# A change to a kernel

A Trainium2 kernel in raw Bass. Each change is traced through the code before it is run; then its result is given, and at the end why.

## The inputs

The reference program's inputs, by name, type and shape:

~~~text
x: float32 [16, 224, 512]
ctx_1024: float32 [16, 750, 512]
ctxb_2048x32: float32 [16, 750, 32]
g_xattn: float32 [1]
g_ffn: float32 [1]
L0_xattn_Wq: float32 [512, 512]
L0_xattn_bq: float32 [512]
L0_xattn_Wk: float32 [512, 512]
L0_xattn_bk: float32 [512]
L0_xattn_Wv: float32 [512, 512]
L0_xattn_bv: float32 [512]
L0_xattn_Wo: float32 [512, 512]
L0_xattn_bo: float32 [512]
L0_ffn_router_w: float32 [512, 16]
L0_ffn_wg_r: float32 [16, 512, 128]
L0_ffn_wu_r: float32 [16, 512, 128]
L0_ffn_wd_r: float32 [16, 128, 512]
L0_ffn_wg_s: float32 [2, 512, 256]
L0_ffn_wu_s: float32 [2, 512, 256]
L0_ffn_wd_s: float32 [2, 256, 512]
~~~

## The kernel

This version passes the check below. Parts that the changes do not touch are left out, as marked.

~~~python
from contextlib import ExitStack
import concourse.bass as bass
from concourse import mybir
F32 = mybir.dt.float32
F32R = mybir.dt.float32r
BF16 = mybir.dt.bfloat16
I32 = mybir.dt.int32
U32 = mybir.dt.uint32
ACT = mybir.ActivationFunctionType
ALU = mybir.AluOpType
AX = mybir.AxisListType
P = 128
B, L, D = 16, 224, 512
S, NF = 750, 32
H, DH = 16, 32
DC = D // P
HC = H // DC
QT, QW = 2, L // 2
KT, KW = 6, S // 6
# ... lines 20 to 24 left out
HALF_N = (512, S - 512)
HALF_K = (376, S - 376)
# ... lines 27 to 33 left out
BODY = ("V4", "V5", "O0", "SH1", "O1", "XT0", "XT1", "K0a", "Q0", "K0b", "SH2", "Q1", "K1a",
        "K1b", "K2a", "K2b", "K3a", "SH3", "K3b", "YT0", "YT1", "LG", "V0", "V1", "SH0", "V2", "V3")
# ... lines 36 to 42 stand in the diff
BEFORE = len(SETUP) + len(FIRST) - ITEMS
def place(b, name):
    if not isinstance(b, int):
        return BEFORE + BODY.index(name)
    if b < 0:
        return SETUP.index(name)
    if b == 0:
        return len(SETUP) + FIRST.index(name)
    if b < B - 1:
# ... lines 52 to 63 stand in the diff
def attention_phase(nc, x, ctx_t, ctxb, g_xattn, wq, bq, wk, bk, wv, bv, wo, bo, router_w,
                    x1, xn_rows, xn_cols, logits, ws_gu, ws_d, g_ffn, weights, parts, shared,
                    xc, xc_parts, tanh_g2):
    q_dram = nc.dram_tensor("q_parts", (B, DC, HC, 2, DH, L), F32, kind="Internal").ap()
    k_dram = nc.dram_tensor("k_parts", (B, DC, 2, HC, DH, S), F32, kind="Internal").ap()
    energy_dram = nc.dram_tensor("energy", (B, S), F32, kind="Internal").ap()
    gate_dram = nc.dram_tensor("gate", (B, S), F32, kind="Internal").ap()
    SC = MID_S // P
    es = ExitStack()
    with es:
        def sb(name, shape, dt=F32):
            return es.enter_context(nc.sbuf_tensor(name, shape, dt))
        def ps(name, shape):
            return es.enter_context(nc.psum_tensor(name, shape, F32))
# ... lines 78 to 87 stand in the diff
        fresh = sb("fresh", [P, 2, HALF_K[0]])
        k_hi = sb("k_hi", [P, 2, S], F32R)
        k_lo = sb("k_lo", [P, 2, S], F32R)
        with ExitStack() as first_use:
            ctxb_sb = first_use.enter_context(nc.sbuf_tensor("ctxb_sb", [ROWS, B * S * NF // ROWS], F32))
        with ExitStack() as last_use:
            gate_sb = last_use.enter_context(nc.sbuf_tensor("gate_sb", [P, SC, GTOK], F32))
            up_sb = last_use.enter_context(nc.sbuf_tensor("up_sb", [P, SC, GTOK], F32))
            d_raw = last_use.enter_context(nc.sbuf_tensor("d_raw", [P, DC, D], F32))
            last_use.enter_context(nc.sbuf_tensor("two_chunks_end", [P, 2 * HC * S - 2 * SC * GTOK - DC * D], F32))
            hid_hi = last_use.enter_context(nc.sbuf_tensor("hid_hi_l", [P, SC, GTOK], F32R))
            hid_lo = last_use.enter_context(nc.sbuf_tensor("hid_lo_l", [P, SC, GTOK], F32R))
            total = last_use.enter_context(nc.sbuf_tensor("total_in_last", [QW, GT, D], F32))
        k_stack = sb("k_stack", [P, H, S], F32R)
# ... lines 102 to 114 left out
        gate_b = sb("gate_b", [P, S])
# ... lines 116 to 138 left out
        proj = [ps(f"proj{i}", [P, 512]) for i in range(BANKS)]
# ... lines 140 to 174 left out
        shared_in = sem("shared_in")
        shared_hi = sem("shared_hi")
        shared_lo = sem("shared_lo")
# ... lines 178 to 180 left out
        silu_done = sem("silu_done_l")
# ... lines 182 to 192 left out
        proj_done = [sem(f"proj_done{i}") for i in range(BANKS)]
        proj_read = [sem(f"proj_read{i}") for i in range(BANKS)]
# ... lines 195 to 222 left out
            return b * DC * TICKS + c * TICKS + u
        def phases(b, c, p):
# ... lines 225 to 230 stand in the diff
            return q_hi, q_lo
        flat_p = probs_t[:, :, :, :].rearrange("p r j q -> p (r j q)")
        ENERGY_ROWS = ROWS
        ENERGY_EACH = B * S // ENERGY_ROWS
# ... lines 235 to 243 left out
        def _(sp):
# ... lines 245 to 259 left out
            def load_gate(n):
                sp.dma_start(gate_b[:, :], gate_dram[bass.ds(n, 1), :].broadcast_to([P, S])).then_inc(gate_loaded, 16)
            def store_q(n, i, b):
                sp.wait_ge(proj_read[bank_of(b, f"Q{i}")], turn_of(b, f"Q{i}") + 1)
# ... lines 264 to 267 left out
            def store_k(n, c):
                sp.wait_ge(lo_done, n * KEY_N + KEYS.index(f"K{c}b") + 1)
# ... lines 270 to 288 left out
            def store_x1(m, b):
                wait_both(proj_read[bank_of(b, "O0")], turn_of(b, "O0") + 1,
                          proj_read[bank_of(b, "O1")], turn_of(b, "O1") + 1)
# ... lines 292 to 297 left out
            def store_cols(m, b):
                wait_both(proj_read[bank_of(b, "YT0")], turn_of(b, "YT0") + 1,
                          proj_read[bank_of(b, "YT1")], turn_of(b, "YT1") + 1)
                sp.dma_start(xn_cols[bass.ds(m, 1), :, :, :].rearrange("a p c q -> p (a c) q"), xn_t[:, :, :])\
                    .then_inc(cols_stored, 16)
            def store_logits(m, b):
                sp.wait_ge(proj_read[bank_of(b, "LG")], turn_of(b, "LG") + 1)
# ... lines 305 to 331 left out
            def batch(b, first, last):
                n = b + 1
                if not last:
                    if first:
                        sp.wait_ge(proj_done[bank_of(-1, "XT1")], turn_of(-1, "XT1") + 1)
# ... lines 337 to 344 left out
                        sp.wait_ge(ctx_lo_done[i], B * 2)
                    load_columns(sp, xc, xn_cols, 0, columns_in)
# ... lines 347 to 354 stand in the diff
                    sp.wait_ge(columns_lo, DC)
                    load_columns(sp, xc, xn_cols, 1, columns_in)
# ... lines 357 to 368 left out
                if last:
                    sp.wait_ge(st_done, ticks(b, 2, 0))
                    sp.dma_start(d_raw[:, :, :], ws_d.rearrange("(c p) n -> p c n", p=P)).then_inc(shared_in, 16)
# ... lines 372 to 385 left out
            sp.dma_start(total[:, :, :], x1[0:GTOK, :].rearrange("(t p) d -> p t d", p=QW)).then_inc(shared_in, 16)
# ... lines 387 to 398 left out
        def _(pool):
# ... lines 400 to 410 left out
            def remainder(lo, full, hi):
                return nc.gpsimd.tensor_tensor(lo, full, hi.bitcast(F32), ALU.subtract)
            def norm_factor(p, normalized=None):
# ... lines 414 to 426 left out
                nc.gpsimd.tensor_tensor(neg_mean[:, :], zeros[0:QW, :], neg_mean[:, :], ALU.subtract)\
# ... lines 428 to 515 left out
        def _(act):
            def ctx_high(n, d, b=None):
# ... lines 518 to 520 left out
                elif b is not None:
                    act.wait_ge(proj_done[bank_of(b, "V5")], turn_of(b, "V5") + 1)
                act.activation(ctx_hi[:, d, :], ctx_raw[:, d, :], ACT.Copy).then_inc(ctx_hi_done, 1)
            def query_high(n, i, b):
                bank = bank_of(b, f"Q{i}")
                act.wait_ge(proj_done[bank], turn_of(b, f"Q{i}") + 1)
                if not (isinstance(n, int) and n == 0):
                    act.wait_ge(q_stored, Q_SET * (n * 2 + i))
                for k in range(2):
                    c = 2 * i + k
                    ins = act.activation(query_parts(n, i)[0][:, k, :], proj[bank][:, k * L:(k + 1) * L], ACT.Identity, bias=bq_col[:, c:c + 1])
                ins.then_inc(q_hi_done, 1)
            def key_high(n, name, b):
                s, c, at, w = key_half(name)
                act.wait_ge(proj_read[bank_of(b, name)], turn_of(b, name) + 1)
# ... lines 536 to 539 left out
                act.activation(k_hi[:, c % 2, at:at + w], fresh[:, s % 2, 0:w], ACT.Copy).then_inc(hi_done, 1)
            def copy_values(n, kt, b):
                bank = bank_of(b, f"V{kt}")
                act.wait_ge(proj_done[bank], turn_of(b, f"V{kt}") + 1)
                if not (isinstance(n, int) and n == 0):
                    act.wait_ge(pv_done, phases(n - 1, DC - 1, kt // 2) + 1)
                act.activation(v_sb[0:KW, kt, :], proj[bank][0:KW, :], ACT.Copy).then_inc(proj_read[bank], 1)
            def copy_turned(b, name, t):
                bank = bank_of(b, name)
                act.wait_ge(proj_done[bank], turn_of(b, name) + 1)
                act.activation(xn_t[:, :, t * QW:(t + 1) * QW],
                               proj[bank][:, 0:DC * QW].rearrange("p (c q) -> p c q", c=DC), ACT.Copy)\
                    .then_inc(proj_read[bank], 1)
# ... lines 553 to 567 left out
            def shift_high(b, c, body):
                bank = bank_of(body, f"SH{c}")
                act.wait_ge(proj_done[bank], turn_of(body, f"SH{c}") + 1)
                if not (isinstance(b, int) and b == 0 and c == 0):
                    act.wait_ge(shift_in, SHIFT_SET * (b * DC + c))
                act.activation(shift_rows[:, 0, :], proj[bank][0:HC * QT, 0:QW], ACT.Copy).then_inc(shift_hi_done, 1)
# ... lines 574 to 592 stand in the diff
                act.activation(hid_hi[:, j, :], gate_sb[:, j, :], ACT.Copy).then_inc(hid_hi_done, 1)
            def place_shift(b, c, body):
                act.wait_ge(proj_read[bank_of(body, f"SH{c}")], turn_of(body, f"SH{c}") + 1)
# ... lines 596 to 617 left out
            for d in range(DC):
                act.activation(wv_hi[:, d, :], wv_tmp[:, d, :], ACT.Copy).then_inc(wv_hi_done, 1)
# ... lines 620 to 622 left out
            for d in range(DC):
                act.activation(wk_hi[:, d, :], wk_tmp[:, d, :], ACT.Copy).then_inc(wk_hi_done, 1)
            act.wait_ge(gate_out, 16)
            act.dma_start(gate_b[:, :], gate_dram[0:1, :].broadcast_to([P, S])).then_inc(gate_loaded, 16)
# ... lines 627 to 638 left out
            def batch(b, first, last):
                n = b + 1
                for u in range(TICKS):
                    exponential(b, 0, u)
                    if u == 3:
# ... lines 644 to 651 stand in the diff
                        ctx_high(n, (4, 6, 7, 8).index(u), b)
                    if u == 7:
# ... lines 654 to 656 left out
                for u in range(TICKS):
                    exponential(b, 1, u)
# ... lines 659 to 668 stand in the diff
                        copy_turned(b, f"XT{u}", u)
                    if not last and u == 6:
# ... lines 671 to 679 left out
                    if not first and u in (8, 9):
                        if u == 8:
                            act.wait_ge(x1_stored, b * 16)
# ... lines 683 to 696 stand in the diff
                        key_high(n, "K1a", b)
                    if not last and u == 4:
# ... lines 699 to 706 left out
                        key_high(n, "K2b", b)
                    if not last and u == 10:
# ... lines 709 to 722 stand in the diff
                        copy_values(n, 0, b)
                    if not last and u == 7:
# ... lines 725 to 731 left out
                        copy_values(n, 3, b)
            batch(0, True, False)
# ... lines 734 to 755 stand in the diff
            def link(ins, base=0):
                links[0] += 1
# ... lines 758 to 773 left out
            def result_statistics(body, p, base):
                for t in ("O0", "O1"):
                    dve.wait_ge(proj_read[bank_of(body, t)], turn_of(body, t) + 1)
                norm_statistics(x_res, p, base)
            def copy_logits(b, m):
                bank = bank_of(b, "LG")
                dve.wait_ge(proj_done[bank], turn_of(b, "LG") + 1)
                dve.wait_ge(logits_stored, PRE["logits_stored"] + m * 16)
                nc.vector.tensor_copy(logit_sb[:, :, :].rearrange("p t e -> p (t e)"), proj[bank][0:QW, 0:QT * E_R])\
                    .then_inc(proj_read[bank], 1)
            def add_result(b, t, m):
# ... lines 785 to 787 left out
                dve.wait_ge(proj_done[bank], turn_of(b, name) + 1)
                nc.vector.scalar_tensor_tensor(x_res[:, t, :], proj[bank][0:QW, :], tanh_g[0:QW, :], x_res[:, t, :],
                                               ALU.mult, ALU.add).then_inc(proj_read[bank], 1)
            def ctx_remainder(n, d):
                dve.wait_ge(ctx_hi_done, n * DC + d + 1)
                nc.vector.tensor_tensor(ctx_lo[:, d, :], ctx_raw[:, d, :], ctx_hi[:, d, :].bitcast(F32), ALU.subtract)\
                    .then_inc(ctx_lo_done[d % 2], 1)
# ... lines 795 to 802 stand in the diff
                nc.vector.tensor_tensor(xc_parts[:, 1, d, :], xc[:, d, :], xc_parts[:, 0, d, :].bitcast(F32), ALU.subtract)\
                    .then_inc(columns_lo, 1)
            def hidden(j):
                dve.wait_ge(silu_done, j + 1)
                nc.vector.tensor_tensor(gate_sb[:, j, :], gate_sb[:, j, :], up_sb[:, j, :], ALU.mult).then_inc(hid_done, 1)
            def hidden_low(j):
                dve.wait_ge(hid_hi_done, j + 1)
                nc.vector.tensor_tensor(hid_lo[:, j, :], gate_sb[:, j, :], hid_hi[:, j, :].bitcast(F32), ALU.subtract)\
                    .then_inc(hid_lo_done, 1)
            def query_low(n, i, b):
                bank = bank_of(b, f"Q{i}")
                dve.wait_ge(q_hi_done, n * 2 + i + 1)
                for k in range(2):
                    c = 2 * i + k
                    high, low = query_parts(n, i)
                    ins = nc.vector.scalar_tensor_tensor(low[:, k, :], proj[bank][:, k * L:(k + 1) * L], bq_col[:, c:c + 1],
                                                         high[:, k, :].bitcast(F32), ALU.add, ALU.subtract)
                ins.then_inc(proj_read[bank], 1)
            def gate_keys(n, name, b):
                s, c, at, w = key_half(name)
                bank = bank_of(b, name)
                dve.wait_ge(proj_done[bank], turn_of(b, name) + 1)
# ... lines 825 to 828 left out
                nc.vector.scalar_tensor_tensor(fresh[:, s % 2, 0:w], proj[bank][:, 0:w], bk_col[:, c:c + 1],
                                               gate_b[:, at:at + w], ALU.add, ALU.mult).then_inc(proj_read[bank], 1)
            def maximum(b, h, t):
                dve.wait_ge(scored, pieces(b, h, t) + 1)
                nc.vector.tensor_reduce(neg_max[:, h // HC % 2, h % HC, t:t + 1], score[0:QW, 0:S], axis=AX.X, op=ALU.max,
# ... lines 834 to 839 left out
            def shift_low(b, c, body):
                bank = bank_of(body, f"SH{c}")
                dve.wait_ge(shift_hi_done, b * DC + c + 1)
                nc.vector.tensor_tensor(shift_rows[:, 1, :], proj[bank][0:HC * QT, 0:QW], shift_rows[:, 0, :].bitcast(F32),
                                        ALU.subtract).then_inc(proj_read[bank], 1)
            def normalize_output(b, c, base, body=None):
                dve.wait_ge(summed, b * DC + c + 1)
                if body is not None:
                    dve.wait_ge(proj_done[bank_of(body, "O1")], turn_of(body, "O1") + 1)
# ... lines 849 to 873 left out
            for d in range(DC):
                dve.wait_ge(wv_hi_done, d + 1)
                nc.vector.tensor_tensor(wv_lo[:, d, :], wv_tmp[:, d, :], wv_hi[:, d, :].bitcast(F32), ALU.subtract)\
                    .then_inc(wv_lo_done, 1)
            query_low(0, 1, -1)
            for d in range(DC):
                dve.wait_ge(wk_hi_done, d + 1)
                nc.vector.tensor_tensor(wk_lo[:, d, :], wk_tmp[:, d, :], wk_hi[:, d, :].bitcast(F32), ALU.subtract)\
# ... lines 882 to 906 left out
            def batch(b, first, last):
# ... lines 908 to 936 left out
                    columns_low(0, 2)
                    columns_low(0, 3)
# ... lines 939 to 964 stand in the diff
                    query_low(n, 1, b)
# ... lines 966 to 980 left out
                if last:
                    shared_low(DC)
# ... lines 983 to 985 left out
                else:
                    shared_low(DC + 1)
                next_maximum(b, 17, 1)
                if last:
                    shared_low(DC + 2)
# ... lines 991 to 993 left out
                else:
                    shared_low(DC + 3)
# ... lines 996 to 1015 left out
            links[0] = 0
# ... lines 1017 to 1032 stand in the diff
                                               ALU.mult, ALU.add).then_inc(total_ready, 1)
            copy_logits(B, B - 1)
        @block.tensor
        def _(pe):
            pe.wait_ge(consts, 6)
            def take_proj(b, name):
                if not (isinstance(b, int) and turn_of(b, name) == 0):
                    pe.wait_ge(proj_read[bank_of(b, name)], turn_of(b, name))
                return proj[bank_of(b, name)]
            def turn_x(n, t, b):
                bank = take_proj(b, f"XT{t}")
# ... lines 1044 to 1047 left out
                ins.then_inc(proj_done[bank_of(b, f"XT{t}")], 1)
            def turn_result(m, t, b):
                bank = take_proj(b, f"YT{t}")
# ... lines 1051 to 1054 left out
                ins.then_inc(proj_done[bank_of(b, f"YT{t}")], 1)
            def route(t, b):
                bank = take_proj(b, "LG") if t == 0 else proj[bank_of(b, "LG")]
                pe.wait_ge(proj_read[bank_of(b, f"YT{t}")], turn_of(b, f"YT{t}") + 1)
# ... lines 1059 to 1061 left out
                if t == QT - 1:
                    ins.then_inc(proj_done[bank_of(b, "LG")], 1)
            def project_q(i, b, steps):
                name = f"Q{i}"
                bank = take_proj(b, name) if steps[0] == 0 else proj[bank_of(b, name)]
                if steps[0] == 0 and i == 0:
                    for t in range(QT):
                        pe.wait_ge(proj_read[bank_of(b, f"XT{t}")], turn_of(b, f"XT{t}") + 1)
                for step in range(*steps):
# ... lines 1071 to 1074 left out
                if steps[1] == 2 * DC:
                    ins.then_inc(proj_done[bank_of(b, name)], 1)
            def project_k(n, name, b, chunks):
                _, c, at, w = key_half(name)
                bank = take_proj(b, name) if chunks[0] == 0 else proj[bank_of(b, name)]
# ... lines 1080 to 1085 left out
                if chunks[1] == DC:
                    ins.then_inc(proj_done[bank_of(b, name)], 1)
            def project_v(kt, b, chunks):
                name = f"V{kt}"
                bank = take_proj(b, name) if chunks[0] == 0 else proj[bank_of(b, name)]
# ... lines 1091 to 1096 left out
                if chunks[1] == DC:
                    ins.then_inc(proj_done[bank_of(b, name)], 1)
            def project_out(m, t, b, chunks):
                name = f"O{t}"
                bank = take_proj(b, name) if chunks[0] == 0 else proj[bank_of(b, name)]
# ... lines 1102 to 1106 left out
                if chunks[1] == DC:
                    ins.then_inc(proj_done[bank_of(b, name)], 1)
# ... lines 1109 to 1124 left out
            def turn_shift(b, c, body):
                bank = take_proj(body, f"SH{c}")
                pe.wait_ge(maxed, pieces(b, c * HC + HC, 0))
                nc.tensor.transpose(bank[0:HC * QT, 0:QW], neg_max[:, c % 2, :, :].rearrange("q j t -> q (j t)"),
                                    ident[0:QW, 0:QW]).then_inc(proj_done[bank_of(body, f"SH{c}")], 1)
# ... lines 1130 to 1140 left out
            def attend(b, c, p):
# ... lines 1142 to 1145 left out
                for k in range(2):
                    kt = 2 * p + k
                    for j in range(HC):
                        at = (c * HC + j) * DH
                        ins = nc.tensor.matmul(pv[j * DH:(j + 1) * DH, 0:L], v_sb[0:KW, kt, at:at + DH],
                                               probs_t[0:KW, (c * PHASES + p) % 2, j, k * L:(k + 1) * L],
# ... lines 1152 to 1158 stand in the diff
                    if name == "G0":
                        pe.wait_ge(columns_lo, d + 1)
                        pe.wait_ge(shared_lo, d + 1)
                    for n, (wp, part) in enumerate((("gu_hi", 0), ("gu_hi", 1), ("gu_lo", 0))):
# ... lines 1163 to 1169 stand in the diff
                    pe.wait_ge(exped, ticks(B - 1, 3, TICKS))
                    pe.wait_ge(maxed, pieces(B, 0, 0))
                    pe.wait_ge(shared_lo, 2 * DC)
                for t in range(GT):
                    for n, (hp, wp) in enumerate(((hid_hi, "d_hi"), (hid_hi, "d_lo"), (hid_lo, "d_hi"))):
                        ins = nc.tensor.matmul(down_bank[t][0:QW, :], hp[:, j, t * QW:(t + 1) * QW], shared[wp][:, j, :],
# ... lines 1176 to 1231 left out
            def batch(b, first, last):
# ... lines 1233 to 1286 left out
                    project_k(n, "K0a", b, (1, 2))
                next_scores(b, 10, 1)
# ... lines 1289 to 1321 stand in the diff
                if not last:
                    project_k(n, "K0b", b, (2, 3))
# ... lines 1324 to 1381 stand in the diff
                if not last:
# ... lines 1383 to 1408 stand in the diff
                if not last:
# ... lines 1410 to 1444 stand in the diff
                    project_v(0, b, (0, 1))
                score_columns(b, 3, 3)
# ... lines 1447 to 1449 left out
                if not first:
                    route(0, b)
# ... lines 1452 to 1459 stand in the diff
                if not last:
# ... lines 1461 to 1480 stand in the diff
                if not last:
# ... lines 1482 to 1507 stand in the diff
            batch(0, True, False)
            with pe.Fori(1, B - 1) as b:
                batch(b, False, False)
            batch(B - 1, False, True)
            attend(B - 1, 3, 2)
            sum_up(B - 1, 3)
# ... lines 1514 to 1519 stand in the diff
                turn_result(B - 1, t, B)
            down(3)
# ... lines 1522 to 1524 left out
MID_S = 512
GATE_UP = 2 * MID
NTK = B * QT
GT = 4
GROUPS, GTOK = NTK // GT, GT * QW
# ... lines 1530 to 1536 left out
def experts_phase(nc, x1, xn_rows, xn_cols, logits, w_gu, w_d, shared, xc, xc_parts, tanh_g2, out):
    y_slots = nc.dram_tensor("y_slots", (USED_TILES * P, D), F32, kind="Internal").ap()
    outer = ExitStack()
    with outer:
        def sb(name, shape, dt=F32):
            return outer.enter_context(nc.sbuf_tensor(name, shape, dt))
        sb("sd_hi_place", [P, DC, D])
        sb("columns_place", [P, 3 * DC * GTOK])
# ... lines 1545 to 1551 left out
        inner = ExitStack()
        with inner:
            def sbi(name, shape, dt=F32):
                return inner.enter_context(nc.sbuf_tensor(name, shape, dt))
# ... lines 1556 to 1568 left out
            head_and_slots(nc, x1, xn_rows, xn_cols, logits, w_gu, w_d, shared, gu_sb, d_sb, ident2, routed_in, down_in,
# ... lines 1570 to 1574 left out
        shared_and_combine(nc, x1, xn_cols, y_slots, shared, tanh_g2, weight, slot_i, xc, xc_parts, xc_in, xc_ready,
# ... lines 1576 to 1579 left out
def slot_work(nc):
    with ExitStack() as es:
        def sb(name, shape, dt=F32):
            return es.enter_context(nc.sbuf_tensor(name, shape, dt))
        return {
            "logit": sb("logit", [QW, NTK, E_R]),
            "before": sb("before", [QW, P]),
# ... lines 1587 to 1600 left out
def head_and_slots(nc, x1, xn_rows, xn_cols, logits, w_gu, w_d, shared, gu_sb, d_sb, ident2, routed_in, down_in,
                   tanh_g2, weight, slot_i, slot_token, tile_expert, prev_expert, xc, xc_parts, work,
                   y_sb, total_stored, gather_at, xg, index_ready, gathered):
    es = ExitStack()
    with es:
        def sb(name, shape, dt=F32):
            return es.enter_context(nc.sbuf_tensor(name, shape, dt))
        def ps(name):
            return es.enter_context(nc.psum_tensor(name, [P, 512], F32))
        def sem(name):
            return es.enter_context(nc.semaphore(name))
        SC = MID_S // P
        LOADS = 4
        logit, before, ones, slot_iota, slot_iota_h, probs2, picked, any_pick, slot_e, key, run_t, row_hot, in_tile, full, passed = (
            work[name] for name in ("logit", "before", "ones", "slot_iota", "slot_iota_h", "probs2", "picked", "any_pick",
                                    "slot_e", "key", "run_t", "row_hot", "in_tile", "full", "passed"))
        xc_hi, xc_lo = xc_parts[:, 0, :, :], xc_parts[:, 1, :, :]
        silu_s = sb("silu_h", [P, 2, GTOK])
        hid_s = sb("hid_h", [P, 2, GTOK])
        hid_hi = sb("hid_hi_h", [P, SC, GTOK], F32R)
        hid_lo = sb("hid_lo_h", [P, SC, GTOK], F32R)
# ... lines 1622 to 1680 left out
        def _(sp):
            def load_total(h):
                g = FIRST_IN_BLOCK + h
                sp.dma_start(total[:, :, :], x1[g * GTOK:(g + 1) * GTOK, :].rearrange("(t p) d -> p t d", p=QW))\
# ... lines 1685 to 1751 left out
        def _(act):
            def columns_high(g, d):
                act.wait_ge(columns_in, 16 * BATCHES * g)
                act.wait_ge(up_done, SC * g)
                act.activation(xc_hi[:, d, :], xc[:, d, :], ACT.Copy).then_inc(columns_hi, 1)
            def silu(g, j):
                act.wait_ge(gate_done, SC * g + j + 1)
                if SC * g + j >= 2:
                    act.wait_ge(hid_done, SC * g + j - 1)
                act.activation(silu_s[:, j % 2, :], gate_bank[:, 0:GTOK], ACT.Silu).then_inc(silu_done, 1)
            def hidden_high(g, j):
                act.wait_ge(hid_done, SC * g + j + 1)
                if g:
                    act.wait_ge(down_done, GT * g)
                act.activation(hid_hi[:, j, :], hid_s[:, j % 2, :], ACT.Copy).then_inc(hid_hi_done, 1)
# ... lines 1767 to 1804 left out
        def _(dve):
# ... lines 1806 to 1814 left out
            def hidden(g, j):
                dve.wait_ge(silu_done, SC * g + j + 1)
                dve.wait_ge(up_done, SC * g + j + 1)
                nc.vector.tensor_tensor(hid_s[:, j % 2, :], silu_s[:, j % 2, :], up_bank[:, 0:GTOK], ALU.mult)\
                    .then_inc(hid_done, 1)
            def hidden_low(g, j):
                dve.wait_ge(hid_hi_done, SC * g + j + 1)
                nc.vector.tensor_tensor(hid_lo[:, j, :], hid_s[:, j % 2, :], hid_hi[:, j, :].bitcast(F32), ALU.subtract)\
                    .then_inc(hid_lo_done, 1)
# ... lines 1824 to 1851 left out
            nc.vector.tensor_tensor(probs2[:, :, :], logit[:, :, :], by_expert(top[:, :]), ALU.subtract).then_inc(shifted, 1)
# ... lines 1853 to 2019 left out
def split_columns(nc, dve, xc, xc_parts, chain, at, xc_ready, chunks=range(DC)):
    high, low = xc_parts[:, 0, :, :], xc_parts[:, 1, :, :]
    ahead = 0
    for n, d in enumerate(chunks):
# ... lines 2024 to 2027 left out
        nc.vector.tensor_tensor(low[:, d, :], xc[:, d, :], high[:, d, :].bitcast(F32), ALU.subtract).then_inc(xc_ready, 1)
def routed_experts(nc, xn_rows, xn_cols, y_slots, gu_sb, d_sb, ident2, slot_token, tile_expert, prev_expert,
# ... lines 2030 to 2032 left out
    with es:
        def sb(name, shape, dt=F32):
            return es.enter_context(nc.sbuf_tensor(name, shape, dt))
        def ps(name):
            return es.enter_context(nc.psum_tensor(name, [P, 512], F32))
        def sem(name):
            return es.enter_context(nc.semaphore(name))
# ... lines 2040 to 2103 left out
        def _(act):
            def copy_y(q, k, i, first):
# ... lines 2106 to 2110 left out
                act.activation(y_sb[:, k, :], y_bank[k % 2][:, :], ACT.Copy).then_inc(y_copied, 1)
# ... lines 2112 to 2222 left out
def shared_and_combine(nc, x1, xn_cols, y_slots, shared, tanh_g2, weight, slot_i, xc, xc_parts, xc_in, xc_ready,
                       total_stored, y_stored, out):
    es = ExitStack()
    with es:
        def sb(name, shape, dt=F32):
            return es.enter_context(nc.sbuf_tensor(name, shape, dt))
        def ps(name):
            return es.enter_context(nc.psum_tensor(name, [P, 512], F32))
        def sem(name):
            return es.enter_context(nc.semaphore(name))
        SC = MID_S // P
# ... lines 2234 to 2334 left out
        def _(act):
            for g in range(HEAVY):
# ... lines 2337 to 2339 left out
                for j in range(SC):
                    act.wait_ge(gate_done2, SC * g + j + 1)
                    act.wait_ge(hid_done3, PRE4["hid_done3"] + SC * g + j - 1)
                    act.activation(silu_s[:, j % 2, :], gate_bank[j % 2][:, 0:GTOK], ACT.Silu).then_inc(silu_done3, 1)
# ... lines 2344 to 2462 left out
def program(nc, x, ctx_t, ctxb, g_xattn, wq, bq, wk, bk, wv, bv, wo, bo,
# ... lines 2464 to 2469 left out
    with memory:
# ... lines 2471 to 2473 left out
        shared = {
# ... lines 2475 to 2478 left out
        with ExitStack() as under_wq:
            shared["d_hi"] = under_wq.enter_context(nc.sbuf_tensor("sd_hi", [P, DC, D], F32R))
# ... lines 2481 to 2485 left out
~~~

## The check

Each version is built for the chip and then run in the instruction-level simulator with its race detector on. The run must end, and the outputs must be finite and agree with the reference within bounds. A version can fail by a data race, a semaphore race, a deadlock, NaN or inf, wrong values, a read of memory that it has not written, or a refusal by the build. The simulator fills memory that was never written with NaN and refuses most reads of bytes that still belong to an earlier tile. The race detector takes semaphore waits and drains, with what follows from them, as order. Queue order serves between TensorE's matmuls and transposes, except in the row-tile case below; on another engine it does not order a compute instruction's write after an earlier compute instruction's read, whatever the distance. It also counts as data races, when nothing orders them, two engines on one PSUM bank and 32-partition quadrant, reads included; two matmuls from different row tiles of one tiling mode into one bank and quadrant; and two Pool instructions in which different Q7 cores both read or both write the same 16 partitions, the cores being counted from each operand's start partition. A wait on an engine's compute instruction covers its earlier compute instructions. Most reads of SBUF or PSUM bytes last written under another tensor's name are refused, padding included.

## Change 1, to the kernel above

~~~diff
--- before.py
+++ after.py
@@ -36,7 +36,8 @@
 OF_LAST = ("O0", "O1", "YT0", "YT1", "LG")
 SETUP = ("XT0", "XT1", "Q0", "Q1", "V0", "V1", "K0a", "K0b", "K1a", "K1b", "K2a", "K2b", "K3a", "K3b", "V2", "SH0", "V3")
 FIRST = tuple(i for i in BODY if i not in OF_LAST)
-LAST = ("V4", "V5", "O0", "SH1", "O1", "G0", "SH2", "U0", "G1", "U1", "SH3", "G2", "YT0", "YT1", "LG", "U2", "G3", "U3")
+LAST = ("V4", "V5", "O0", "SH1", "O1", "G0", "U0", "SH2", "G1", "U1", "G2", "SH3", "YT0", "YT1", "LG", "U2")
+BEHIND = ("O0", "O1", "G3", "U3", "YT0", "YT1", "LG")
 KEYS = ("K0a", "K0b", "K1a", "K1b", "K2a", "K2b", "K3a", "K3b")
 BANKS = 3
 ITEMS = len(BODY)
@@ -52,12 +53,14 @@
         return b * ITEMS + BEFORE + BODY.index(name)
     if b == B - 1:
         return b * ITEMS + BEFORE + LAST.index(name)
-    return (B - 1) * ITEMS + BEFORE + len(LAST) + OF_LAST.index(name)
+    return (B - 1) * ITEMS + BEFORE + len(LAST) + BEHIND.index(name)
 def bank_of(b, name):
     return place(b, name) % BANKS
 def turn_of(b, name):
     turn = place(b, name) // BANKS
     return turn if isinstance(b, int) else b * (ITEMS // BANKS) + turn
+def body_of(name):
+    return B - 1 if name in LAST else B
 def key_half(name):
     half = "ab".index(name[2])
     return KEYS.index(name), int(name[1]), half * HALF_K[0], HALF_K[half]
@@ -78,10 +81,12 @@
         def sem(name):
             return es.enter_context(nc.semaphore(name))
         wk_hi, wk_lo, wv_hi, wv_lo = (weights[:, i, :].rearrange("p (c n) -> p c n", c=DC) for i in range(4))
+        with ExitStack() as last_use:
+            gu_last = last_use.enter_context(nc.sbuf_tensor("gu_last", [P, 2 * MID_S], F32))
         wq_sb = sb("wq_sb", [P, DC, D])
         with ExitStack() as last_use:
-            last_use.enter_context(nc.sbuf_tensor("columns_end", [P, 3 * DC * GTOK], F32))
-            gu_raw = last_use.enter_context(nc.sbuf_tensor("gu_raw", [P, DC, 2 * MID_S], F32))
+            last_use.enter_context(nc.sbuf_tensor("context_end", [P, 2 * DC * S], F32))
+            gu_raw = last_use.enter_context(nc.sbuf_tensor("gu_raw", [P, DC - 1, 2 * MID_S], F32))
         ctx_raw = sb("ctx_raw", [P, DC, S])
         ctx_hi = sb("ctx_hi", [P, DC, S], F32R)
         ctx_lo = parts[:, 0:DC * S].rearrange("p (c s) -> p c s", c=DC)
@@ -225,6 +230,8 @@
             return b * DC * PHASES + c * PHASES + p
         def pieces(b, h, t):
             return b * PIECES + h * QT + t
+        def gu_part(c):
+            return gu_raw[:, c, :] if c < DC - 1 else gu_last[:, :]
         def query_parts(n, i):
             if isinstance(n, int) and n == 0 and i == 1:
                 return k_hi[:, 1, 0:2 * L].rearrange("p (k q) -> p k q", k=2), k_lo[:, 1, 0:2 * L].rearrange("p (k q) -> p k q", k=2)
@@ -347,8 +354,8 @@
                 load_stack(b, 3, None if first else ticks(b, 0, 0))
                 if last:
                     sp.dma_start(gain2_col, g_ffn.rearrange("(a n) -> a n", a=1).broadcast_to([P, 1])).then_inc(bias_in, 16)
-                    sp.wait_ge(proj_done[bank_of(b, "V5")], turn_of(b, "V5") + 1)
-                    sp.dma_start(gu_raw[:, :, :], ws_gu).then_inc(shared_in, 16)
+                    sp.dma_start(gu_raw[:, :, :], ws_gu[:, 0:DC - 1, :]).then_inc(shared_in, 16)
+                    sp.dma_start(gu_last[:, :], ws_gu[:, DC - 1, :]).then_inc(shared_in, 16)
                 if not first:
                     store_x1(b - 1, b)
                 if last:
@@ -574,19 +581,24 @@
             def shared_high(i):
                 c = i % DC
                 if i < DC:
-                    act.wait_ge(shared_in, 16)
-                    act.activation(shared["gu_hi"][:, c, :], gu_raw[:, c, :], ACT.Copy).then_inc(shared_hi, 1)
+                    act.wait_ge(shared_in, 32)
+                    act.activation(shared["gu_hi"][:, c, :], gu_part(c), ACT.Copy).then_inc(shared_hi, 1)
                 else:
-                    act.wait_ge(shared_in, 32)
+                    act.wait_ge(shared_in, 48)
+                    act.wait_ge(shared_lo, DC)
                     act.activation(shared["d_hi"][:, c, :], d_raw[:, c, :], ACT.Copy).then_inc(shared_hi, 1)
             def columns_high(g, d):
                 act.wait_ge(columns_in, 16 * BATCHES * (g + 1))
                 act.activation(xc_parts[:, 0, d, :], xc[:, d, :], ACT.Copy).then_inc(columns_hi, 1)
             def copy_product(name, j, dst):
-                bank = bank_of(B - 1, name)
-                act.wait_ge(proj_done[bank], turn_of(B - 1, name) + 1)
+                b = body_of(name)
+                bank = bank_of(b, name)
+                act.wait_ge(proj_done[bank], turn_of(b, name) + 1)
                 act.activation(dst[:, j, :], proj[bank][:, 0:GTOK], ACT.Copy).then_inc(proj_read[bank], 1)
             def silu(j):
+                for name in (f"G{j}", f"U{j}"):
+                    b = body_of(name)
+                    act.wait_ge(proj_read[bank_of(b, name)], turn_of(b, name) + 1)
                 act.activation(gate_sb[:, j, :], gate_sb[:, j, :], ACT.Silu).then_inc(silu_done, 1)
             def hidden_high(j):
                 act.wait_ge(hid_done, j + 1)
@@ -644,8 +656,11 @@
                         copy_values(b, 4, b)
                     if u == 5:
                         copy_values(b, 5, b)
-                    if last and u in (6, 7, 9, 10):
-                        columns_high(0, (6, 7, 9, 10).index(u))
+                    if last and u in (6, 7):
+                        for d in (2 * u - 12, 2 * u - 11):
+                            columns_high(0, d)
+                    if last and u >= 8:
+                        shared_high(u - 8)
                     if u == 8:
                         place_shift(b, 1, b)
                     if not last and u in (4, 6, 7, 8):
@@ -659,10 +674,10 @@
                     if last and u == 0:
                         act.wait_ge(bias_in, 48)
                         act.activation(tanh_g2[:, :], gain2_col, ACT.Tanh).then_inc(tanh_ready, 1)
-                    if last and u in (1, 2, 3, 4):
-                        shared_high(u - 1)
-                    if last and u == 11:
+                    if last and u == 6:
                         copy_product("G0", 0, gate_sb)
+                    if last and u == 9:
+                        copy_product("U0", 0, up_sb)
                     if not last and u in (0, 1):
                         if u == 0 and not first:
                             act.wait_ge(cols_stored, b * 16)
@@ -683,14 +698,14 @@
                         normalize(x_res, u - 8, xn2_ready, 2 * b if last else 2 * b + 1)
                 for u in range(TICKS):
                     exponential(b, 2, u)
-                    if last and u == 3:
-                        copy_product("U0", 0, up_sb)
-                    if last and u in (4, 5, 6, 9):
-                        shared_high(DC + (4, 5, 6, 9).index(u))
-                    if last and u == 7:
+                    if last and u == 0:
                         copy_product("G1", 1, gate_sb)
+                    if last and u == 4:
+                        copy_product("U1", 1, up_sb)
+                    if last and u in (5, 6, 7, 9):
+                        shared_high(DC + (5, 6, 7, 9).index(u))
                     if last and u == 10:
-                        copy_product("U1", 1, up_sb)
+                        copy_product("G2", 2, gate_sb)
                     if not last and u == 0:
                         query_high(n, 1, b)
                     if not last and u == 2:
@@ -709,14 +724,10 @@
                         key_high(n, "K3a", b)
                 for u in range(TICKS):
                     exponential(b, 3, u)
-                    if last and u == 1:
-                        copy_product("G2", 2, gate_sb)
                     if not first and u in (0, 1):
                         copy_turned(b, f"YT{u}", u)
-                    if last and u == 7:
+                    if last and u == 9:
                         copy_product("U2", 2, up_sb)
-                    if last and u == 10:
-                        copy_product("G3", 3, gate_sb)
                     if not last and u == 1:
                         key_high(n, "K3b", b)
                     if not last and u == 6:
@@ -734,22 +745,22 @@
             with act.Fori(1, B - 1) as b:
                 batch(b, False, False)
             batch(B - 1, False, True)
+            for j in range(SC - 1):
+                silu(j)
+            for j in range(SC - 1):
+                hidden_high(j)
+            copy_product("G3", 3, gate_sb)
             copy_product("U3", 3, up_sb)
-            silu(0)
-            silu(1)
-            hidden_high(0)
-            silu(2)
-            silu(3)
-            for j in range(1, SC):
-                hidden_high(j)
-            for d in range(DC):
-                columns_high(1, d)
+            silu(SC - 1)
             act.wait_ge(x1_stored, B * 16)
             for t in range(QT):
                 normalize(x_res, t, xn2_ready, 2 * B - 1)
+            hidden_high(SC - 1)
             act.wait_ge(cols_stored, PRE["cols_stored"] + (B - 1) * 16)
             for t in range(QT):
                 copy_turned(B, f"YT{t}", t)
+            for d in range(DC):
+                columns_high(1, d)
         @block.vector
         def _(dve):
             links = [0]
@@ -795,8 +806,10 @@
             def shared_low(i):
                 c = i % DC
                 dve.wait_ge(shared_hi, i + 1)
-                lo, raw, hi = (shared["gu_lo"], gu_raw, shared["gu_hi"]) if i < DC else (shared["d_lo"], d_raw, shared["d_hi"])
-                nc.vector.tensor_tensor(lo[:, c, :], raw[:, c, :], hi[:, c, :].bitcast(F32), ALU.subtract)\
+                lo, raw, hi = (shared["gu_lo"], gu_part(c), shared["gu_hi"]) if i < DC else (shared["d_lo"], d_raw[:, c, :], shared["d_hi"])
+                if i == 0:
+                    dve.wait_ge(proj_done[bank_of(B - 1, "V5")], turn_of(B - 1, "V5") + 1)
+                nc.vector.tensor_tensor(lo[:, c, :], raw, hi[:, c, :].bitcast(F32), ALU.subtract)\
                     .then_inc(shared_lo, 1)
             def columns_low(g, d):
                 dve.wait_ge(columns_hi, g * DC + d + 1)
@@ -939,26 +952,24 @@
                 next_maximum(b, 10, 1)
                 if not first:
                     result_statistics(b, 2 * b if last else 2 * b + 1, base)
+                if last:
+                    shared_low(0)
+                    shared_low(1)
                 next_maximum(b, 11, 0)
+                if last:
+                    shared_low(2)
+                    shared_low(3)
                 next_maximum(b, 11, 1)
                 normalize_output(b, 0, base, None if first else b)
-                if last:
-                    shared_low(0)
                 next_maximum(b, 12, 0)
                 if not last:
                     gate_keys(n, "K0a", b)
                     query_low(n, 0, b)
-                else:
-                    shared_low(1)
                 next_maximum(b, 12, 1)
-                if last:
-                    shared_low(2)
                 shift_low(b, 2, b)
                 if not last:
                     gate_keys(n, "K0b", b)
                 next_maximum(b, 13, 0)
-                if last:
-                    shared_low(3)
                 next_maximum(b, 13, 1)
                 next_maximum(b, 14, 0)
                 if not last:
@@ -1017,16 +1028,18 @@
             hidden(0)
             hidden_low(0)
             normalize_output(B - 1, 3, base)
-            for j in range(1, SC):
+            for j in range(1, SC - 1):
                 hidden(j)
                 hidden_low(j)
             for t in range(QT):
                 add_result(B, t, B - 1)
             result_statistics(B, 2 * B - 1, base)
+            hidden(SC - 1)
+            hidden_low(SC - 1)
             for d in range(DC):
                 columns_low(1, d)
             dve.wait_ge(tanh_ready, 2)
-            dve.wait_ge(shared_in, 48)
+            dve.wait_ge(shared_in, 64)
             for t in range(GT):
                 dve.wait_ge(down_done, t + 1)
                 nc.vector.scalar_tensor_tensor(total[:, t, :], down_bank[t][0:QW, :], tanh_g2[0:QW, :], total[:, t, :],
@@ -1152,7 +1165,8 @@
                                                start=(kt == 0), stop=(kt == KT - 1))
                 ins.then_inc(pv_done, 1)
             def product(name, steps):
-                bank = take_proj(B - 1, name) if steps[0] == 0 else proj[bank_of(B - 1, name)]
+                b = body_of(name)
+                bank = take_proj(b, name) if steps[0] == 0 else proj[bank_of(b, name)]
                 j = int(name[1])
                 at = j * P + (MID_S if name[0] == "U" else 0)
                 for d in range(*steps):
@@ -1163,7 +1177,7 @@
                         ins = nc.tensor.matmul(bank[:, 0:GTOK], shared[wp][:, d, at:at + P], xc_parts[:, part, d, :],
                                                start=(d == 0 and n == 0), stop=(d == DC - 1 and n == 2))
                 if steps[1] == DC:
-                    ins.then_inc(proj_done[bank_of(B - 1, name)], 1)
+                    ins.then_inc(proj_done[bank_of(b, name)], 1)
             def down(j):
                 pe.wait_ge(hid_lo_done, j + 1)
                 if j == 0:
@@ -1289,33 +1303,41 @@
                 if not last:
                     project_k(n, "K0a", b, (2, 3))
                 score_columns(b, 1, 2)
+                if last:
+                    product("G0", (0, 1))
                 if not last:
                     project_k(n, "K0a", b, (3, 4))
                 score_columns(b, 1, 3)
+                if last:
+                    product("G0", (1, 2))
                 attend(b, 0, 2)
                 sum_up(b, 0)
                 next_scores(b, 11, 0)
                 if not last:
                     project_q(0, b, (0, 3))
                 score_columns(b, 1, 4)
+                if last:
+                    product("G0", (2, 3))
                 if not last:
                     project_q(0, b, (3, 4))
                 next_scores(b, 11, 1)
                 if not last:
                     project_q(0, b, (4, 5))
                 score_columns(b, 1, 5)
+                if last:
+                    product("G0", (3, 4))
                 if not last:
                     project_q(0, b, (5, 8))
                 score_columns(b, 1, 6)
+                if last:
+                    product("U0", (0, 2))
                 next_scores(b, 12, 0)
-                if last:
-                    product("G0", (0, 1))
                 if not last:
                     project_k(n, "K0b", b, (0, 1))
                 score_columns(b, 1, 7)
+                if last:
+                    product("U0", (2, 4))
                 attend(b, 1, 0)
-                if last:
-                    product("G0", (1, 2))
                 if not last:
                     project_k(n, "K0b", b, (1, 2))
                 next_scores(b, 12, 1)
@@ -1324,58 +1346,58 @@
                 turn_shift(b, 2, b)
                 score_columns(b, 1, 8)
                 if last:
-                    product("G0", (2, 3))
+                    product("G1", (0, 1))
                 if not last:
                     project_k(n, "K0b", b, (3, 4))
                     project_q(1, b, (0, 2))
                 score_columns(b, 1, 9)
+                if last:
+                    product("G1", (1, 2))
                 next_scores(b, 13, 0)
-                if last:
-                    product("G0", (3, 4))
                 if not last:
                     project_q(1, b, (2, 5))
                 score_columns(b, 1, 10)
+                if last:
+                    product("G1", (2, 3))
                 attend(b, 1, 1)
-                if last:
-                    product("U0", (0, 1))
                 if not last:
                     project_q(1, b, (5, 6))
                 next_scores(b, 13, 1)
                 score_columns(b, 1, 11)
                 if last:
-                    product("U0", (1, 2))
+                    product("G1", (3, 4))
                 if not last:
                     project_q(1, b, (6, 8))
                     project_k(n, "K1a", b, (0, 2))
                 score_columns(b, 2, 0)
+                if last:
+                    product("U1", (0, 1))
                 next_scores(b, 14, 0)
-                if last:
-                    product("U0", (2, 3))
                 if not last:
                     project_k(n, "K1a", b, (2, 4))
                 score_columns(b, 2, 1)
                 if last:
-                    product("U0", (3, 4))
+                    product("U1", (1, 2))
                 if not last:
                     project_k(n, "K1b", b, (0, 2))
                 next_scores(b, 14, 1)
                 score_columns(b, 2, 2)
                 if last:
-                    product("G1", (0, 1))
+                    product("U1", (2, 3))
                 if not last:
                     project_k(n, "K1b", b, (2, 3))
                 score_columns(b, 2, 3)
+                if last:
+                    product("U1", (3, 4))
                 attend(b, 1, 2)
                 sum_up(b, 1)
                 next_scores(b, 15, 0)
-                if last:
-                    product("G1", (1, 2))
                 if not last:
                     project_k(n, "K1b", b, (3, 4))
                     project_k(n, "K2a", b, (0, 1))
                 score_columns(b, 2, 4)
                 if last:
-                    product("G1", (2, 3))
+                    product("G2", (0, 1))
                 if not last:
                     project_k(n, "K2a", b, (1, 2))
                 next_scores(b, 15, 1)
@@ -1383,26 +1405,24 @@
                     project_k(n, "K2a", b, (2, 3))
                 score_columns(b, 2, 5)
                 if last:
-                    product("G1", (3, 4))
+                    product("G2", (1, 2))
                 if not last:
                     project_k(n, "K2a", b, (3, 4))
                     project_k(n, "K2b", b, (0, 2))
                 score_columns(b, 2, 6)
+                if last:
+                    product("G2", (2, 3))
                 next_scores(b, 16, 0)
-                if last:
-                    product("U1", (0, 1))
                 if not last:
                     project_k(n, "K2b", b, (2, 3))
                 score_columns(b, 2, 7)
+                if last:
+                    product("G2", (3, 4))
                 attend(b, 2, 0)
-                if last:
-                    product("U1", (1, 2))
                 if not last:
                     project_k(n, "K2b", b, (3, 4))
                 next_scores(b, 16, 1)
                 score_columns(b, 2, 8)
-                if last:
-                    product("U1", (2, 3))
                 if not last:
                     project_k(n, "K3a", b, (0, 1))
                 turn_shift(b, 3, b)
@@ -1410,35 +1430,25 @@
                     project_k(n, "K3a", b, (1, 3))
                 score_columns(b, 2, 9)
                 next_scores(b, 17, 0)
-                if last:
-                    product("U1", (3, 4))
                 if not last:
                     project_k(n, "K3a", b, (3, 4))
                 score_columns(b, 2, 10)
                 attend(b, 2, 1)
-                if last:
-                    product("G2", (0, 1))
                 if not last:
                     project_k(n, "K3b", b, (0, 1))
                 next_scores(b, 17, 1)
                 score_columns(b, 2, 11)
-                if last:
-                    product("G2", (1, 2))
                 if not last:
                     project_k(n, "K3b", b, (1, 3))
                 if not first:
                     turn_result(b - 1, 0, b)
                 score_columns(b, 3, 0)
                 next_scores(b, 18, 0)
-                if last:
-                    product("G2", (2, 3))
                 if not last:
                     project_k(n, "K3b", b, (3, 4))
                 if not first:
                     turn_result(b - 1, 1, b)
                 score_columns(b, 3, 1)
-                if last:
-                    product("G2", (3, 4))
                 next_scores(b, 18, 1)
                 score_columns(b, 3, 2)
                 if not last:
@@ -1452,8 +1462,6 @@
                 score_columns(b, 3, 4)
                 if not first:
                     route(1, b)
-                if last:
-                    product("U2", (0, 2))
                 if not last:
                     project_v(0, b, (1, 2))
                 next_scores(b, 19, 1)
@@ -1461,20 +1469,20 @@
                     project_v(0, b, (2, 3))
                 score_columns(b, 3, 5)
                 if last:
-                    product("U2", (2, 4))
+                    product("U2", (0, 1))
                 if not last:
                     project_v(0, b, (3, 4))
                     project_v(1, b, (0, 1))
                 score_columns(b, 3, 6)
+                if last:
+                    product("U2", (1, 2))
                 next_scores(b, 20, 0)
-                if last:
-                    product("G3", (0, 1))
                 if not last:
                     project_v(1, b, (1, 2))
                 score_columns(b, 3, 7)
+                if last:
+                    product("U2", (2, 3))
                 attend(b, 3, 0)
-                if last:
-                    product("G3", (1, 2))
                 if not last:
                     project_v(1, b, (2, 3))
                 next_scores(b, 20, 1)
@@ -1482,26 +1490,20 @@
                     turn_shift(n, 0, b)
                 score_columns(b, 3, 8)
                 if last:
-                    product("G3", (2, 4))
+                    product("U2", (3, 4))
                 if not last:
                     project_v(1, b, (3, 4))
                     project_v(2, b, (0, 1))
                 score_columns(b, 3, 9)
                 next_scores(b, 21, 0)
-                if last:
-                    product("U3", (0, 1))
                 if not last:
                     project_v(2, b, (1, 2))
                 score_columns(b, 3, 10)
                 attend(b, 3, 1)
-                if last:
-                    product("U3", (1, 2))
                 if not last:
                     project_v(2, b, (2, 3))
                 next_scores(b, 21, 1)
                 score_columns(b, 3, 11)
-                if last:
-                    product("U3", (2, 4))
                 if not last:
                     project_v(2, b, (3, 4))
                     project_v(3, b, (0, 4))
@@ -1514,6 +1516,8 @@
             down(0)
             for t in range(QT):
                 project_out(B - 1, t, B, (0, 4))
+            product("G3", (0, 4))
+            product("U3", (0, 4))
             for j in (1, 2):
                 down(j)
             for t in range(QT):
~~~

### Trace

1. The hunks in order.
 - `LAST` drops from 18 to 16 items; G3 and U3 move to the new `BEHIND`; `body_of` is added.
 - `gu_last` (1024 words) takes the first half of the later `wq_sb`. `gu_raw` shrinks to 3 chunks and starts 6000 words behind `wq_sb` instead of 5376. `gu_part` picks between them.
 - SP: the V5 wait goes; two loads follow, each `shared_in` +16.
 - ACT: waits become 32 and 48, plus `shared_lo >= DC`; `silu` gains `proj_read` waits; columns, shared and product copies move; the tail is reordered.
 - DVE: V5 wait in `shared_low(0)`; moved `shared_low`; tail reordered; final wait 64.
 - PE: products rescheduled; G3 and U3 follow the last `project_out`.

2. Banks and turns. `SETUP` has 17 items and `FIRST` 22, so `BEFORE` = 17+22-27 = 12. Batch 15 starts at 15*27+12 = 417, bank 0, turn 139. As bank/turn: V4 0/139, V5 1/139, O0 2/139, SH1 0/140, O1 1/140, G0 2/140, U0 0/141, SH2 1/141, G1 2/141, U1 0/142, G2 1/142, SH3 2/142, YT0 0/143, YT1 1/143, LG 2/143, U2 0/144. `BEHIND` starts at 433: O0 1/144, O1 2/144, G3 0/145, U3 1/145, YT0 2/145, YT1 0/146, LG 1/146. No turn is skipped or doubled. The printed PE order is G0, U0, SH2, G1, U1, G2, SH3, YT0, YT1, LG, U2, then O0, O1, G3, U3, YT0, YT1, which agrees in every bank.

3. Does SP overwrite live bytes without the V5 wait? `ctx_raw` and `ctx_hi` are 3000 words each. `gu_raw` now starts at 6000 and ends at 9072, over `fresh` (6000-6752), `k_hi` (to 8252) and part of `k_lo`. It no longer touches `ctx_hi`, which V5 reads. The key stores wait `lo_done`; `load_stack(b, 3, ...)` precedes the load and reads the DRAM copy of K3, but its waits are left out. The old `gu_raw` (5376-9472) covered these key buffers too, and V5 says nothing about their stores. The printed change adds no key bytes. The V5 reason is gone with the address.

4. `gu_last` lies on `wq_sb`. Q1 for n=15 is projected in batch 14. SP's `store_q` waits `proj_read[bank_of(b, f"Q{i}")]`, raised by `query_low` behind `proj_done`. SP is therefore behind the last PE query projection, and batch 15 has none. `gu_last` is written under its own name before `gu_part(3)` reads it.

5. `sd_hi` sits "under_wq", so `d_hi` plausibly covers `gu_last`. ACT's chunk 3 read and its later `d_hi` write are not ordered by ACT's queue for the detector. `act.wait_ge(shared_lo, DC)` orders them: `shared_low(3)` waits `shared_hi` 4, which covers ACT's read, and is itself DVE's last read of `gu_last`.

6. Are `gu_hi` and `gu_lo` written too early over weights or context parts? `shared` has lines left out. ACT starts chunk 0 at u=8 of c=0, after `copy_values(b, 5, b)` at u=5 waited V5. DVE has its own new V5 wait. K projections ended in batch 14; ACT's `key_high` waited on them. `columns_high` at u=6 and 7 gives d = 0,1 then 2,3, also behind u=5, so its write over `ctx_hi` is ordered.

7. Semaphore mixing on `shared_in`. Totals are 16+16+16+16 = 64. The wait for 32 could be met wrongly only if the d_raw DMA were in flight. That DMA waits `st_done` at `ticks(b, 2, 0)`; PE by then has passed `attend(b, 1, 1)`, which consumes ACT's c=1 exponentials, issued behind all four waits in c=0. Closed. The wait for 48 needs d_raw, issued during c=2. The waits before the `total` load are left out, and no printed line moves them.

8. Deadlock in c=0/c=1. PE reaches G0 step 0 after score (1,2), with `next_scores(b, 10, 1)` already issued, and needs `shared_lo` 1. DVE gives 1 and 2 after maximum (10,1). Step 2 needs 3, which follows maximum (11,0); `next_scores(b, 11, 0)` precedes that step. Step 3 needs 4, placed before maximum (11,1). DVE needs `shared_hi` 4, from ACT at c=0 u=11, whose score PE has issued. `result_statistics` needs O1, and the complete hunk from score (1,2) on holds no `project_out`, so O1 was issued earlier. No cycle.

9. Bank release. U0 waits SH1 (`shift_low`). G1 after (1,8) waits G0, copied at c=1 u=6. U1 after (2,0) waits U0, copied at u=9. G2 after (2,4) waits SH2. SH3 waits G1, copied at c=2 u=0. YT0 waits U1, u=4. YT1 after (3,0) waits G2, u=10. U2 after (3,5) waits YT0, c=3 u=0. Each copy is of a product PE finished before that tick's score: G0 after (1,5), U0 (1,7), G1 (1,11), U1 (2,3), G2 (2,7), U2 (3,8).

10. Destination bytes. `gate_sb` is words 0-1792 of `k_stack` and `up_sb` 1792-3584; head chunk 0 ends at 3000. G0 and U0 j=0 fall in chunk 0, whose scoring ended before c=1. U2 reaches 3136, in chunk 1, and is copied in c=3. `proj_done` of each product orders ACT behind PE's earlier key reads. `d_raw` begins at 3584, clear of U3.

11. Tail, deadlock again. ACT: silu 0-2, hidden_high 0-2, G3, U3, silu 3, normalize, hidden_high 3, YT copies, columns. DVE: hidden 0, normalize_output, hidden 1-2, add_result, statistics, hidden 3, columns_low. PE: down 0, O0, O1, G3, U3, down 1-2, YT, down 3. U3 waits O0 read by `add_result`, which needs `hid_hi_done` 3, given before ACT waits on G3. Normalize needs the statistics, issued before `hidden(3)`; `hidden(3)` needs `silu_done` 4, before normalize. YT1 waits G3 read and down(3) waits `hid_lo_done` 4; both precede. ACT's copy of YT0 does not hold back `hidden_high(SC - 1)`. No cycle.

12. `columns_high(1, d)` overwrites the `xc_parts` that G3 and U3 read later than before. `copy_product("U3", ...)` has waited the U3 `proj_done`, and PE finishes in order. `columns_low(1, d)` waits `columns_hi`. SP's reload of `xc` waits `columns_lo` DC, so all group 0 reads are over.

13. In-place `silu` reads ACT's own copies. The new waits on `proj_read` at turn+1 cover both G and U: for U3 bank 1 at 146. The next bank 1 item, LG, is taken only after that value, so no other increment can meet it. `hidden` then reads behind `silu_done`. `hid_hi` and `hid_lo` come after exponential (3,11), so key chunks 2 and 3 are finished.

14. `shared_high(DC+..)` at c=2 u=5,6,7,9 feeds DVE's `shared_low(DC..)`. As for maxima, PE's progress to those ticks needs only maxima up to (15,1) for SH3. No loop appears.

15. Weighing. No fault was found. The riskiest new access is the early load of `gu_last` over `wq_sb` and the later `d_hi` write over it; SP's `store_q` wait closes the first and `act.wait_ge(shared_lo, DC)` the second. The remaining risk is in left-out waits of `load_stack` and the exact place of `shared`. The forecast is a pass.

Verdict before the run: it passes the check (chance of passing: 84 in 100).

### Result

The version passed the check. It also gave the right result on a Trainium2 chip.

## Why change 1 passed

A near version failed with a data race:

~~~text
RaceCondition: Single-core race (core 0)
READ(gate_sb) without proper synchronization with prior op WRITE(gate_sb) which is Activation instruction #1475, but this READ is only synchronized with Activation instructions through #1474.
Prior Instruction I-2339 : ACT Activation wait:S[proj_done0]>=146 out=[dt.float32@gate_sb_set+1344:[[1792, 128], [1, 448]]] in=[dt.float32@proj0_set:[[512, 128], [1, 448]], 0, 1, 0] func=ActivationFunctionType.Copy  update:S[proj_read0]++1
Current Instruction I-2342 : ACT Activation out=[dt.float32@gate_sb_set+1344:[[1792, 128], [1, 448]]] in=[dt.float32@gate_sb_set+1344:[[1792, 128], [1, 448]], 0, 1, 0] func=ActivationFunctionType.Silu  update:S[silu_done_l]++1
~~~

From that version to this one:

~~~diff
--- before.py
+++ after.py
@@ -597,4 +597,7 @@
                 act.activation(dst[:, j, :], proj[bank][:, 0:GTOK], ACT.Copy).then_inc(proj_read[bank], 1)
             def silu(j):
+                for name in (f"G{j}", f"U{j}"):
+                    b = body_of(name)
+                    act.wait_ge(proj_read[bank_of(b, name)], turn_of(b, name) + 1)
                 act.activation(gate_sb[:, j, :], gate_sb[:, j, :], ACT.Silu).then_inc(silu_done, 1)
             def hidden_high(j):
~~~

The easiest place to break is the tail `silu(SC - 1)`: in place, it reads the quarter of `gate_sb` that `copy_product("G3", 3, gate_sb)` has just written, with only the U3 copy between. Both are ACT instructions, and for the checker queue order there is no completion.

G3 is place 435: bank 0, turn 145. The near message shows its copy, I-2339, waiting `S[proj_done0]>=146` and writing `gate_sb_set+1344` (3 x 448). I-2342 is the Silu on those same bytes, ordered only through #1474, one short of #1475. The U3 copy's wait gives no path either: U3 is in bank 1, and `take_proj` makes it wait for O0's read, not for G3's.

The differing lines make ACT wait `proj_read` of bank 0 at 146, which the G3 copy itself raises, so that write is complete. The rule is the check's: order comes from waits and drains. The U wait, bank 1 at 146, is raised by the later U3 copy; since a wait on an engine's compute instruction covers its earlier compute instructions, it would order this pair too.

The other moves hold as well: `gu_raw` starts at word 6000, clear of `ctx_hi`; `act.wait_ge(shared_lo, DC)` keeps `d_hi` behind the last raw reads.

The trace in hindsight. The forecast was right. Step 13 decided it: it names the in-place read and the waits at turn+1, and its 146 for U3 recounts; G3's is also 146, in bank 0, as the message shows.

Step 15 ranks "the early load of `gu_last`" as riskiest; the near run broke at the G3 copy and Silu instead.

Step 14's "needs only maxima up to (15,1)" holds for SH3.

Steps 3, 5 and 7 rest partly on left-out lines (`load_stack`, the place of `sd_hi`, the waits before the `total` load). The pass settles those doubts for the simulator. The turns and sums to 64 recount correctly.

To carry over. When a reschedule brings an in-place activation close behind the same engine's copy into that tile, look for an explicit drain between them or a wait on the increment of that copy, or of a later compute instruction of the same engine, at its exact turn; an intervening copy whose increment is not waited for orders nothing for the checker.
